# A change to a kernel

A Trainium2 kernel in raw Bass. Each change is traced through the code before it is run; then its result is given, and at the end why.

## The inputs

From the reference program:

~~~python
kernel_name = 'mk_seq_postln_d2_jaxref_r8_17a64d'
~~~

The reference program's inputs, by name, type and shape:

~~~text
L0_attn_x: float32 [8, 512, 128]
L0_attn_Wk: float32 [128, 128]
L0_attn_Wq: float32 [128, 128]
L0_attn_Wv: float32 [128, 128]
L0_attn_Wo: float32 [128, 128]
L0_attn_bo: float32 [128]
L0_attn_kln_g: float32 [8]
L0_attn_kln_b: float32 [8]
L0_attn_qln_g: float32 [8]
L0_attn_qln_b: float32 [8]
L0_ffn_gamma_x: float32 [128]
L0_ffn_gamma_slot: float32 [128]
L0_ffn_slot_embeds: float32 [8, 64, 128]
L0_ffn_w1: float32 [128, 512]
L0_ffn_w2: float32 [512, 128]
L1_attn_Wq: float32 [128, 128]
L1_attn_Wk: float32 [128, 128]
L1_attn_Wv: float32 [128, 128]
L1_attn_Wb: float32 [128, 16]
L1_attn_Wo: float32 [128, 128]
L1_attn_ln1: float32 [128]
L1_attn_ln2: float32 [128]
L1_attn_Wg: float32 [128, 512]
L1_attn_Wu: float32 [128, 512]
L1_attn_Wd: float32 [512, 128]
L1_ffn_w1_w: float32 [512, 128]
L1_ffn_w1_s: float32 [512]
L1_ffn_w2_w: float32 [512, 128]
L1_ffn_w2_s: float32 [512]
L1_ffn_h1_w: float32 [512, 512]
L1_ffn_h1_s: float32 [512]
L1_ffn_h2_w: float32 [512, 512]
L1_ffn_h2_s: float32 [512]
L1_ffn_w3_w: float32 [128, 512]
L1_ffn_w3_s: float32 [128]
~~~

## The kernel

This version passes the check below. Parts that the changes do not touch are left out, as marked.

~~~python
from contextlib import ExitStack
import numpy as np
import concourse.bass as bass
from concourse import mybir
F32 = mybir.dt.float32
F32R = mybir.dt.float32r
BF16 = mybir.dt.bfloat16
I32 = mybir.dt.int32
ALU = mybir.AluOpType
ACT = mybir.ActivationFunctionType
X = mybir.AxisListType.X
P = 128
B, S, D = 8, 512, 128
NT = S // P
NH, HD = 16, 8
NG = NH // 4
NE, NS = 8, 64
N = NE * NS
# ... lines 19 to 22 left out
TS = 64
# ... lines 24 to 26 left out
QUARTER = NC // 4
# ... lines 28 to 38 left out
CREDIT = 1
# ... lines 40 to 43 left out
        self.engine = dict(uses)
# ... lines 45 to 50 left out
    def bank(self, use):
        return self.banks[self.order.index(use) % len(self.banks)]
# ... lines 53 to 56 left out
    def wait_free(self, pe, use, i):
        k = self.order.index(use) - len(self.banks)
        if k >= 0:
            before = self.order[k]
            pe.wait_ge(self.taken[self.engine[before]], CREDIT + self.emptied(before, i))
        else:
            for e, n in self.total.items():
                if n:
                    pe.wait_ge(self.taken[e], CREDIT + i * n)
# ... lines 66 to 70 left out
    def bank(self, use):
        return self.place[use]
    def wait_free(self, pe, use, now, before):
        k = [u for _, u in self.seq].index(use)
        for part, index in ((self.seq[:k], now), (self.seq, before)):
            for h, u in reversed(part):
                if h in index and self.place[u] == self.place[use]:
                    pe.wait_ge(h.taken[h.engine[u]], CREDIT + h.emptied(u, index[h]))
                    return
class Order:
    def __init__(self, eng, done, per, i, first):
        self.eng, self.sem, self.base, self.n, self.first, self.per = eng, done, i * per, 0, first, per
# ... lines 83 to 97 left out
def build(nc, A, out, taps=None):
    ctx = ExitStack()
    with ctx:
        def sb(name, shape, dt=F32):
            return ctx.enter_context(nc.sbuf_tensor(name, shape, dt))
        def sem(name):
            return ctx.enter_context(nc.semaphore(name))
        ps = ctx.enter_context(nc.psum_tensor("ps", [P, 8, 512], F32))
# ... lines 106 to 118 left out
        bias_o = sb("bias_o", [P, D])
        qk_gb = sb("qk_gb", [P, 4])
        slot_T = sb("slot_T", [P, N])
        gamma_x = sb("gamma_x", [P, 1])
        gamma_s = sb("gamma_s", [P, 1])
        e_w = sb("e_w", [P, HID + HC * D])
        e_w1 = e_w[:, 0:HID]
        e_w2 = e_w[:, HID:HID + HC * D].rearrange("p (c d) -> p c d", c=HC)
        w_mix = sb("w_mix", [P, QW])
        w_o1 = sb("w_o1", [P, D])
        ln12 = sb("ln12", [P, 2])
        late = sb("late", [P, 14 * HID])
# ... lines 131 to 136 stand in the diff
        kr = sb("kr", [P, NG, S], F32R)
        hilo = sb("hilo", [P, 2, 2, S], F32R)
# ... lines 139 to 171 left out
        p_mix_late = cm.take(3 * HD, TS)
# ... lines 173 to 191 left out
        c1 = Carve()
# ... lines 193 to 201 left out
        v_aug = c1.take(NT, NH, 32)
# ... lines 203 to 224 left out
        slots = c1.take(N)
# ... lines 226 to 228 left out
        heads_sq = qk_sq.rearrange("p t (w d) -> p (t w) d", d=HD)
# ... lines 230 to 232 left out
        x1T = c1.take(S)
        x2T = c1.take(S)
# ... lines 235 to 240 left out
        c0 = Carve(moe_at)
# ... lines 242 to 249 left out
        c2 = Carve()
# ... lines 251 to 257 left out
        c2.at = prob_at
# ... lines 259 to 277 left out
        h1 = c2.take(4, D)
        y3 = c2.take(4, D)
        y4 = c2.take(4, D)
        x3 = [c2.take(4, D) for _ in range(2)]
        x3_T = c2.take(S)
        x4 = c2.take(4, D)
        gate = c2.take(2, S)
        up = c2.take(2, S)
        w_s = [c2.take(QUARTER * HD, CH, HD + 1) for _ in range(2)]
        k_u = [c2.take(QUARTER * HD, HD, CH + 1) for _ in range(2)]
        live = [tile[:, :, :, CH].rearrange("p (c v) d -> p c v d", v=HD) for tile in k_u]
        v_neg = [tile[:, :, :, HD].rearrange("p (c v) j -> p c v j", v=HD) for tile in w_s]
        st_both = slot_T[:, 256:256 + 64].rearrange("p (k a b) -> p k a b", k=2, a=8)
# ... lines 291 to 296 stand in the diff
        w_loaded = sem("w_loaded")
        consts = sem("consts")
# ... lines 299 to 306 left out
        f_ready, f_act, f_dve = sem("f_ready"), sem("f_act"), sem("f_dve")
# ... lines 308 to 314 left out
        rep_loaded = [sem("rep_loaded_low"), sem("rep_loaded_high")]
# ... lines 316 to 324 left out
        last_loaded, last_added = sem("last_loaded"), sem("last_added")
# ... lines 326 to 328 left out
        norms_done, x2_added = sem("norms_done"), sem("x2_added")
# ... lines 330 to 343 left out
        l_squared, l_kb = sem("l_squared"), sem("l_kb")
# ... lines 345 to 347 left out
        setup_pool = sem("setup_pool")
        counted = [g_ready, g_act, tail_done, scan_done, w_placed, v_negated, f_ready, f_act, f_dve, pv_ready, pv_act, v_placed, front_done, x_loaded, x_biased, t_ready, t_act, t_dve, n_ready, n_act, n_dve, moe_done, rec_done, qk_squared, qk_normed, split_done, *split_stored, *rep_loaded, *max_placed, k_ready, k_dve, s_ready, s_taken, p_ready, p_taken, p_causal, x1_ready, xr_ready, top_ready, inv_ready, x2_ready, proj_stored, x2_stored, m_ready, m_act, m_dve, pairs_made, l_squared, l_kb, norms_done, x2_added, h_done, a1_ready, a1_act, a1_dve, a2_ready, a2_act, a2_dve, gated1, gated2, qk_made, qkd_done, om_made, om_summed, ln3_done, ln4_done, hn_done, x3_ready, x4_ready, stored, dve_done, *sc_loaded, pre_loaded, pre_stored, wy_done, *x2_loaded, h_added, h_squared, o_stored, o_loaded, hist_kept, x1_done]
        F = Handoff(f_ready, {"act": f_act, "dve": f_dve}, [],
# ... lines 351 to 354 left out
        N1 = Handoff(n_ready, {"act": n_act, "dve": n_dve}, [],
                     [(f"pv{g}", "dve") for g in range(NG)] + [("aT", "act"), ("ao", "dve"), ("x1T", "act")])
        T = Handoff(t_ready, {"act": t_act, "dve": t_dve}, [],
# ... lines 358 to 361 left out
        TL = Handoff(m_ready, {"act": m_act, "dve": m_dve}, [],
# ... lines 363 to 365 left out
        G = Handoff(g_ready, {"act": g_act}, [], [("x2T", "act")] + [(f"c{t}", "act") for t in range(NT)])
# ... lines 367 to 389 left out
        PU = len(p_units) // NG
        XL = Handoff(s_ready, {"dve": s_taken}, [], [(f"x{k}", "dve") for k in range(NX)])
        XE = Handoff(s_ready, {"dve": s_taken}, [], [(f"e{k}", "dve") for k in range(NX)])
# ... lines 393 to 400 left out
        turns = [u for _, u in seq if u not in beside]
        pairs = Ring(None, seq, {**{u: 2 * (k % 2) for k, u in enumerate(turns)}, **{u: 6 for u in beside}})
        assert len(turns) % 2 == 0
        shared = [(F, "xT", 7), (T, "L0", 5), (T, "L1", 7), (T, "L2", 4), (F, "qkv0", 5), (XE, beside[0], 7), (F, "qkv1", 4),
                  (F, "qkv2", 5), (XE, beside[1], 7), (F, "qkv3", 4), (T, "L3", 5), (XE, beside[2], 7), (T, "M0", 4),
# ... lines 406 to 421 stand in the diff
            if R is N1 and use == "x1T" and isinstance(b, int) and b == B - 1:
                return border_x1T
            if R is G and isinstance(b, int) and b >= B - 2:
                return border_proj[b][use]
            return ring.bank(use) if use in ring.place else R.bank(use)
        def moe_of(b):
            return (TL, 0) if isinstance(b, int) and b == B - 1 else (T, b)
# ... lines 429 to 457 left out
        def _(sp):
            def load(dst, src, loaded=w_loaded, **kw):
                sp.dma_start(dst, src, **kw).then_inc(loaded, 16)
            def load_x(b, first=False):
                if not first:
                    sp.wait_ge(x_biased, CREDIT + b)
                    sp.wait_ge(f_ready, CREDIT + F.filled("xT", b - 1))
# ... lines 465 to 490 left out
            sp.wait_ge(setup_pool, 4)
# ... lines 492 to 494 left out
            def replicate(b):
                def store_part(j, c, part):
                    sp.dma_start((q_rep, k_rep)[j][:, c, :, :], hilo[:, j, part, :].bitcast(F32)).then_inc(split_stored[j], 16)
                sp.wait_ge(f_dve, CREDIT + F.emptied("qT", b))
                store_part(0, 0, 0)
                store_part(0, 1, 0)
                sp.wait_ge(f_dve, CREDIT + F.emptied("kT", b))
# ... lines 502 to 507 left out
            def load_half(b, half):
                if b > 0:
                    sp.wait_ge(p_ready, CREDIT + (b - 1) * len(p_units) + (half + 1) * (len(p_units) // 2))
                for j, dst in enumerate((qr, kr)):
                    sp.wait_ge(split_stored[j], CREDIT + (b + 1) * 48)
                    gs = slice(2 * half, 2 * half + 2)
                    sp.dma_start(dst[:, gs, :].bitcast(F32),
                                 (q_rep, k_rep)[j].rearrange("(g h) c d t -> (h c d) g t", g=NG)[:, gs, :]) \
                        .then_inc(rep_loaded[half], 16)
            def place_maxima(b, h):
                sp.wait_ge((f_dve, k_dve)[h], CREDIT + (F.emptied("nm0", b), K.emptied("nm1", b))[h])
# ... lines 519 to 521 left out
            def store(b):
                sp.wait_ge(g_act, CREDIT + (b + 1) * len(G.order))
# ... lines 524 to 552 left out
            def turn(b, kept, tail, x):
# ... lines 554 to 559 left out
                if tail is not None:
                    store(tail)
                    store_x2(tail)
# ... lines 563 to 565 left out
                if tail is not None:
                    load_heads(tail)
            sp.wait_ge(f_dve, CREDIT + F.emptied("qT", 0))
            for c, part in ((0, 0), (1, 0)):
                sp.dma_start(q_rep[:, c, :, :], hilo[:, 0, part, :].bitcast(F32)).then_inc(split_stored[0], 16)
            sp.wait_ge(split_done, CREDIT + 1)
# ... lines 572 to 577 stand in the diff
            load_x(1)
            place_maxima(0, 0)
            turn(0, None, None, 2)
# ... lines 581 to 674 left out
        def _(g):
            g.memset(ident[:, :], 0.0).then_inc(setup_pool, 1)
            g.memset(mask_qk[:, :], 0.0).then_inc(setup_pool, 1)
            g.memset(ones_zeros[:, 0, :], 0.0).then_inc(setup_pool, 1)
            g.memset(ones_zeros[:, 1, :], 1.0).then_inc(setup_pool, 1)
            g.wait_ge(setup_pool, 4)
            g.affine_select(out=ident[:, :], in_=ident[:, :], compare_op=ALU.not_equal, fill=1.0,
                            base=0, pattern=[[-1, P]], channel_multiplier=1).then_inc(setup_pool, 1)
            g.affine_select(out=mask_qk[:, :], in_=mask_qk[:, :], compare_op=ALU.is_ge, fill=MASK,
# ... lines 684 to 692 stand in the diff
                g.tensor_tensor(qk_sq, qk, qk, ALU.mult).then_inc(qk_squared, 1)
            def low_part(b, j):
                g.wait_ge(f_dve, CREDIT + F.emptied(("qT", "kT")[j], b))
                g.tensor_tensor(hilo[:, j, 1, :], qk_T[:, j, :], hilo[:, j, 0, :].bitcast(F32), ALU.subtract) \
                    .then_inc(split_done, 1)
            def place_v(b):
                g.wait_ge(pv_ready, CREDIT + b * len(V.order))
                g.tensor_tensor(v_aug[:, :, :, 0:HD], v_new.rearrange("p t (h d) -> p t h d", d=HD),
                                v_aug[:, :, :, HD:HD + 1].broadcast_to([P, NT, NH, HD]), ALU.mult).then_inc(v_placed, 1)
            def add_bias(b, first=False):
                g.wait_ge(x_loaded, CREDIT + (b + 1) * 16)
                if not first:
                    g.wait_ge(n_dve, CREDIT + N1.emptied("ao", b - 1))
                g.tensor_tensor(xbo, xb, bias_o[:, :].unsqueeze(1).broadcast_to([P, NT, D]), ALU.add) \
                    .then_inc(x_biased, 1)
            def causal(b, gg, jt):
                g.wait_ge(p_taken, CREDIT + b * len(p_units) + gg * PU + 2 * jt + 2)
                g.sem_inc(p_arrived, 1)
# ... lines 711 to 713 left out
            def squares_heads(b, front):
                mix, _ = mix_of(b)
                if beside_last(b):
                    g.wait_ge(last_loaded, 32)
                else:
                    g.wait_ge(pre_loaded, CREDIT + (b + 1) * 32)
                if front is not None:
                    g.wait_ge(f_ready, CREDIT + F.filled("kT", front))
                qk_p = mix[:, 0:2 * HD, :].rearrange("p (w d) t -> p w t d", w=2)
                g.tensor_tensor(heads_sq.rearrange("p (w t) d -> p w t d", w=2), qk_p, qk_p, ALU.mult).then_inc(l_squared, 1)
            def scale_heads(b):
                p = heads
                r_q, r_k = p.r[:, 0:TS], p.r[:, TS:2 * TS]
                g.wait_ge(norms_done, CREDIT + (b + 1) * DVE_NORMS)
# ... lines 728 to 736 left out
                g.tensor_tensor(p.kd, p_mix[:, HD:2 * HD, :], r_k.unsqueeze(1).broadcast_to([P, HD, TS]), ALU.mult).then_inc(l_kb, 1)
# ... lines 738 to 745 left out
            def add_combined(b):
                g.wait_ge(t_act, CREDIT + T.emptied("mo", b))
# ... lines 748 to 774 left out
            def last_slot():
                for gg in range(NG):
                    for jt in range(NT):
                        causal(B - 1, gg, jt)
# ... lines 779 to 791 stand in the diff
            slot(0, None, 1, None)
            slot(1, 0, 2, None)
# ... lines 794 to 797 left out
            def out_products(t, h, q, x3_first):
                cs = slice(q * QUARTER, (q + 1) * QUARTER)
                half, hs = q // 2, slice(q % 2 * QUARTER, (q % 2 + 1) * QUARTER)
# ... lines 801 to 822 left out
            def normalise_h(t, h):
                g.wait_ge(h_done, CREDIT + (t + 1) * DVE_H)
                g.tensor_tensor(hn, h1, st_h[:, 3, :].unsqueeze(2).broadcast_to([P, 4, D]), ALU.mult).then_inc(hn_done, 1)
                g.tensor_tensor(x2t[h], x2t[h], h1, ALU.add).then_inc(x2_added, 1)
# ... lines 827 to 856 left out
        def _(pe):
# ... lines 858 to 872 left out
            def fill(use, turn):
                ring.wait_free(pe, use, *turn)
# ... lines 875 to 883 left out
            def project_qkv(b, turn, t):
                pe.wait_ge(f_act, CREDIT + F.emptied("xT", b))
# ... lines 886 to 891 left out
            def scores_for_maxima(b, use, turn):
                k = int(use[1:])
                if k in (0, NX // 2):
                    pe.wait_ge(rep_loaded[k * 2 // NX], CREDIT + (b + 1) * 32)
                it, pr, gs = x_units[k]
                pairs.wait_free(pe, use, *turn)
                at = pairs.bank(use)
                if use in beside:
                    ring.wait_free(pe, use, *turn)
# ... lines 901 to 910 left out
                for bank in banks:
                    last = pe.matmul(bank[:, :, it * P:w], ident_b[:, :],
                                     mask_qk[:, :].unsqueeze(1).broadcast_to([P, len(gs), P]), start=False, stop=True)
                last.then_inc(s_ready, 1)
            def idle_matmuls(n, bank=6):
                for _ in range(n):
                    pe.matmul(ps[:, bank, :], ident_b[:, :], mask_qk[:, :].unsqueeze(1).broadcast_to([P, 4, P]),
                              start=True, stop=True)
            def transpose_maxima(b, turn, h):
                pe.wait_ge(s_taken, CREDIT + b * NX + (h + 1) * (NX // 2))
                transposes(f"nm{h}", turn, [neg_max[:, 8 * h:8 * h + 8, :].rearrange("p h t -> p (h t)")]) \
# ... lines 922 to 927 stand in the diff
                        q = 2 * pr + n
                        rows = slice(32 * q, 32 * q + 32)
                        last = pe.matmul(ps[:, pairs.bank(f"s{k}") + n, 0:S - jt * P], kr[rows, gg, jt * P:(jt + 1) * P],
                                         qr[rows, gg, jt * P:S], start=True, stop=True)
                    last.then_inc(p_ready, 1)
            def products(b, gg, jt):
# ... lines 934 to 937 left out
                pe.wait_ge(p_causal, CREDIT + b * NG * NT + gg * NT + jt + 1)
                bank = ps[:, V.bank(f"pvT{gg}"), :]
# ... lines 940 to 948 left out
            def transpose_att(b, turn):
                pe.wait_ge(n_dve, CREDIT + N1.emptied(f"pv{NG - 1}", b))
                transposes("aT", turn, [att[:, t, :] for t in range(NT)]).then_inc(n_ready, 1)
            def project_att(b, turn):
                pe.wait_ge(n_act, CREDIT + N1.emptied("aT", b))
# ... lines 954 to 958 left out
            def transpose_x1(b, turn):
                pe.wait_ge(xr_ready, CREDIT + b + 1)
                transposes("x1T", turn, [xr[:, t, :] for t in range(NT)]).then_inc(n_ready, 1)
            def token_logits(b, turn, t):
                if t == 0:
                    pe.wait_ge(n_act, CREDIT + N1.emptied("x1T", b))
# ... lines 965 to 969 left out
            def transpose_combine(b, turn, t):
                pe.wait_ge(t_act, CREDIT + T.emptied(f"L{t}", b))
                transposes(f"cT{t}", turn, [comb[:, t, c * P:(c + 1) * P] for c in range(4)]).then_inc(t_ready, 1)
            def transpose_dispatch(b, turn, c):
                pe.wait_ge(t_act, CREDIT + T.emptied(f"M{c}", b))
                transposes(f"dT{c}", turn, [disp_T[:, c, t * P:(t + 1) * P] for t in range(NT)]).then_inc(t_ready, 1)
            def gather_slots(b, turn):
                pe.wait_ge(t_dve, CREDIT + T.emptied("dT3", b))
# ... lines 978 to 983 left out
            def transpose_slots(b, turn):
                pe.wait_ge(t_act, CREDIT + T.emptied("sn", b))
                transposes("slots", turn, [slots_n[:, c, :] for c in range(4)]).then_inc(t_ready, 1)
            def expert_hidden(b, turn, c):
                pe.wait_ge(t_act, CREDIT + T.emptied("slots", b))
                pe.matmul(fill(f"h{c}", turn), e_w1[:, c * P:(c + 1) * P], slots, start=True, stop=True) \
                    .then_inc(t_ready, 1)
            def expert_out(b, turn, ns):
                pe.wait_ge(t_act, CREDIT + T.emptied(f"h{HC - 1}", b))
# ... lines 993 to 999 left out
            def combine(b, turn, ts):
                pe.wait_ge(t_act, CREDIT + T.emptied("pr", b))
# ... lines 1002 to 1008 left out
            def transpose_x2(b, turn):
                pe.wait_ge(x2_ready, CREDIT + b + 1)
                transposes("x2T", turn, [y_sq[:, t, :] for t in range(NT)]).then_inc(g_ready, 1)
            def project(b, turn, j):
                pe.wait_ge(g_act, CREDIT + G.emptied("x2T", b))
# ... lines 1014 to 1016 left out
            def slot(b, moe, front, tail, before, last=False):
# ... lines 1018 to 1021 left out
                def early():
                    nonlocal early_at
                    if b is not None:
                        if early_at == X_LATE:
                            idle_matmuls(1)
# ... lines 1027 to 1031 left out
                    token_logits(moe, turn, 0)
                    token_logits(moe, turn, 1)
                early()
# ... lines 1035 to 1041 stand in the diff
                        if b is not None and gg < NG:
# ... lines 1043 to 1059 stand in the diff
                            if (gg, jt) in ((0, 0), (0, 1)):
                                project_qkv(front, turn, 2 * jt + 1)
                            if (gg, jt) == Q_TURNED:
# ... lines 1063 to 1099 left out
                        if b is not None and (gg, jt) == (4, 1):
                            turn_products(b, turn, 2)
                        if b is not None and gg >= 1:
# ... lines 1103 to 1123 stand in the diff
                        idle_matmuls(40)
                    transpose_x2(tail, turn)
                if chain_only:
                    idle_matmuls(4, 0)
                if b is not None:
                    project_att(b, turn)
                if chain_only:
                    idle_matmuls(2, 0)
# ... lines 1132 to 1146 left out
                for end, piece in zip(UNITS_TO, pieces):
# ... lines 1148 to 1150 left out
                    if end == X_AT and b is not None:
                        if front is not None and not filled:
                            idle_matmuls(2)
# ... lines 1154 to 1156 left out
                    elif filled and front is not None:
                        idle_matmuls(2)
                maxima_to(X_LATE)
                if front is not None and not filled:
                    idle_matmuls(4)
# ... lines 1162 to 1175 stand in the diff
            idle_matmuls(30, 3)
# ... lines 1177 to 1183 stand in the diff
                    turn_weights(6, [raw_slot[:, j, :] for j in range(4)]).then_inc(slot_turned, 1)
                if k == NM_AT:
# ... lines 1186 to 1191 left out
            with pe.Fori(0, B - 4) as i:
                slot(i + 3, i + 2, i + 4, i + 1, {N1: i + 2, K: i + 2, XE: i + 2, AS: i + 2, T: i + 1, F: i + 3, XL: i + 3, G: i})
            turn = slot(B - 1, B - 2, None, B - 3,
                        {N1: B - 2, K: B - 2, XE: B - 2, AS: B - 2, T: B - 3, F: B - 1, XL: B - 1, G: B - 4}, True)
# ... lines 1196 to 1203 left out
            def late_slot_logits(c):
                pe.matmul(late_bank(f"M{c}"), slot_T[:, c * P:(c + 1) * P], x1T, start=True, stop=True).then_inc(m_ready, 1)
            def late_token_logits(t):
                pe.matmul(late_bank(f"L{t}"), x1T[:, t * P:(t + 1) * P], slot_T[:, :], start=True, stop=True).then_inc(m_ready, 1)
# ... lines 1208 to 1210 left out
            def late_hidden(c):
                pe.matmul(late_bank(f"h{c}"), e_w1[:, c * P:(c + 1) * P], slots, start=True, stop=True).then_inc(m_ready, 1)
# ... lines 1213 to 1284 left out
            taken(TL, "cT0")
            late_project(B - 2, 3)
            taken(TL, "cT1")
            for n in range(4):
                for c in range(HC):
                    r = pe.matmul(late_bank("pr")[:, n * P:(n + 1) * P], h_T_late[:, c, n * P:(n + 1) * P], e_w2[:, c, :],
                                  start=(c == 0), stop=(c == HC - 1))
            r.then_inc(m_ready, 1)
            taken(TL, "cT3")
            taken(TL, "pr")
            for t in range(NT):
                for n in range(4):
# ... lines 1297 to 1303 stand in the diff
                taken(G, ("x2T", "c0", "c1", "c2")[j], B - 2)
                late_project(B - 1, j)
            pe.wait_ge(t_act, CREDIT + (B - 1) * T.total["act"])
            pe.wait_ge(t_dve, CREDIT + (B - 1) * T.total["dve"])
            pe.wait_ge(m_act, CREDIT + TL.total["act"])
            pe.wait_ge(m_dve, CREDIT + TL.total["dve"])
            pe.wait_ge(n_act, CREDIT + B * N1.total["act"])
            pe.wait_ge(n_dve, CREDIT + B * N1.total["dve"])
            pe.wait_ge(g_act, CREDIT + B * len(G.order))
            def transposes2(use, turn, srcs):
                ring2.wait_free(pe, use, *turn)
                bank = ps[:, ring2.bank(use), :]
# ... lines 1316 to 1417 left out
        def _(act):
# ... lines 1419 to 1429 left out
            def take_xT(b):
                act.wait_ge(qk_normed, CREDIT + b)
                take(F, "xT", b, xT, lambda p: p).then_inc(f_act, 1)
            def take_qkv(b, t):
# ... lines 1434 to 1437 left out
                act.activation(v_new[:, t, :], ps[:, ring.bank(f"qkv{t}"), 2 * D:3 * D], ACT.Copy).then_inc(f_act, 1)
            def exponential(b, gg, jt, pr):
# ... lines 1440 to 1448 left out
                act.activation(prob[:, gg % 2, 2 * pr:2 * pr + 2, p_off[jt]:p_off[jt] + w],
                               ps[:, bank:bank + 2, 0:w], ACT.Exp).then_inc(p_taken, 1)
            def take_products(b, gg):
                if gg >= 2:
                    act.wait_ge(n_ready, CREDIT + N1.filled(f"pv{gg - 2}", b))
                else:
                    act.wait_ge(n_ready, CREDIT + b * len(N1.order))
                take(V, f"pvT{gg}", b, pv_T[:, gg % 2, :], lambda p: p).then_inc(pv_act, 1)
            def take_logits(b, n, t):
                j, dst = {"L": (0, comb), "M": (1, disp_T)}[n]
                R, _ = moe_of(b)
                act.wait_ge(top_ready, CREDIT + b * 8 + 4 * (j if R is T else 1 - j) + t + 1)
                take(R, f"{n}{t}", b, dst[:, t, :], lambda p: p, ACT.Exp, bias=neg_top[:, j, t:t + 1],
                     accum_out=z_sum[:, j, t:t + 1]).then_inc(R.taken["act"], 1)
            def take_combine(b, t):
                R, _ = moe_of(b)
                take(R, f"cT{t}", b, comb_T[:, :, t * P:(t + 1) * P],
                     lambda p: p.rearrange("p (c s) -> p c s", c=4)).then_inc(R.taken["act"], 1)
            def take_gathered(b):
                R, _ = moe_of(b)
# ... lines 1469 to 1473 left out
            def take_slots(b):
                R, _ = moe_of(b)
                take(R, "slots", b, slots, lambda p: p, ACT.Identity, scale=gamma_x[:, 0:1]).then_inc(R.taken["act"], 1)
            def take_hidden(b, c):
                R, _ = moe_of(b)
                take(R, f"h{c}", b, (h_T if R is T else h_T_late)[:, c, :], lambda p: p, ACT.Gelu).then_inc(R.taken["act"], 1)
            def take_expert_out(b):
                R, _ = moe_of(b)
                take(R, "pr", b, done_e, lambda p: p.rearrange("p (c s) -> p c s", c=4)).then_inc(R.taken["act"], 1)
# ... lines 1483 to 1489 left out
            def take_att(b):
                take(N1, "aT", b, act_T, lambda p: p).then_inc(n_act, 1)
            def take_x2(b):
                take(G, "x2T", b, x2T, lambda p: p).then_inc(g_act, 1)
            def take_projections(b):
                act.wait_ge(proj_stored, CREDIT + b * 32)
                for j in range(3):
                    take(G, f"c{j}", b, proj[:, j, :], lambda p: p, ACT.Silu).then_inc(g_act, 1)
                take(G, "c3", b, beta_s, lambda p: p[0:NH, :], ACT.Tanh, scale=0.5).then_inc(g_act, 1)
            def take_x1(b):
                take(N1, "x1T", b, x1T, lambda p: p).then_inc(n_act, 1)
# ... lines 1501 to 1564 left out
            act.wait_ge(setup_pool, 7)
# ... lines 1566 to 1570 left out
            act.wait_ge(f_dve, CREDIT + F.emptied("kT", 0))
            for c, part in ((0, 0), (2, 0)):
                act.dma_start(k_rep[:, c, :, :], hilo[:, 1, part, :].bitcast(F32)).then_inc(split_stored[1], 16)
            act.wait_ge(split_done, CREDIT + 2)
# ... lines 1575 to 1580 stand in the diff
            act.wait_ge(setup_pool, 8)
            slot(0, None, 1, None)
            slot(1, 0, 2, None)
# ... lines 1584 to 1591 left out
            def make_x2(b):
                act.wait_ge(bias_made, b - B + 4)
                act.wait_ge(x2_stored, CREDIT + b * 16)
                normed(x2, y_moe, st_e).then_inc(x2_made, 1)
            def square_heads(b):
                act.wait_ge(norms_done, CREDIT + b * DVE_NORMS)
                mix, _ = mix_of(b)
                act.activation(heads_sq.rearrange("p (w t) d -> p w t d", w=2),
                               mix[:, 0:2 * HD, :].rearrange("p (w d) t -> p w t d", w=2), ACT.Square).then_inc(l_squared, 1)
# ... lines 1601 to 1623 left out
            make_x2(B - 2)
            take_expert_out(B - 1)
            act.wait_ge(pre_loaded, CREDIT + (B - 2) * 32)
            square_heads(B - 2)
# ... lines 1628 to 1635 stand in the diff
            def take_gu(t, last, c):
                if c >= 2:
# ... lines 1638 to 1762 left out
        def _(v):
# ... lines 1764 to 1799 left out
            def centre_weights(o):
# ... lines 1801 to 1806 left out
                v.tensor_copy(w_qkv[:, 2 * D:3 * D], ps[:, 6, 2 * D:3 * D]).then_inc(att_taken, 1)
# ... lines 1808 to 1817 left out
            def finish_weights(o):
                v.wait_ge(slot_turned, 1)
                v.wait_ge(w_final, 1)
                v.tensor_scalar(slot_T[:, :], ps[:, 6, :], gamma_s[:, 0:1], None, ALU.mult).then_inc(slot_taken, 1)
# ... lines 1822 to 1827 left out
            def norms(b, between=None):
# ... lines 1829 to 1834 left out
                v.tensor_tensor(qk_n.rearrange("p t (g d) -> p (t g) d", d=HD),
                                qk.rearrange("p t (g d) -> p (t g) d", d=HD),
                                qk_r.unsqueeze(2).broadcast_to([P, P, HD]), ALU.mult).then_inc(qk_normed, 1)
# ... lines 1838 to 1847 left out
            def maximum(b, use):
                k = int(use[1:])
                it, pr, gs = x_units[k]
# ... lines 1851 to 1861 left out
            def start_finish(b):
                o = Order(v, tail_done, DVE_TAIL, b, CREDIT - (NT if isinstance(b, int) and b == B - 1 else 0))
                if not isinstance(b, int) or b < B - 1:
                    v.wait_ge(moe_done, CREDIT + b + 1)
                moments(o, y_moe, bn1, st_e, NT)
                return o
            def make_rms(b, o):
                s = st_e
                o.mark(v.tensor_scalar(s[:, 3, :], s[:, 2, :], 1.0 + 1e-6, RSQRT_SCALE * LN_EPS * 1e-6, ALU.mult, ALU.add))
                o.step(v.tensor_scalar(s[:, 2, :], s[:, 2, :], RSQRT_SCALE * LN_EPS, None, ALU.add))
                rsqrt(o, s[:, 4:6, :], s[:, 2:4, :], s[:, 6:8, :])
                v.wait_ge(g_ready, CREDIT + b * len(G.order))
                apply(o, y_sq, y_moe, s, s[:, 5, :]).then_inc(x2_ready, 1)
            def centre_root(s):
                v.scalar_tensor_tensor(s[:, 3, :], s[:, 0, :], -1.0, s[:, 4, :], ALU.mult, ALU.mult).then_inc(bias_made, 1)
            def make_x2(b, o):
                v.wait_ge(x2_stored, CREDIT + b * 16)
                o.step(apply(o, x2, y_moe, st_e, st_e[:, 4, :]))
                o.end('DVE_TAIL')
            def finish(b):
                o = start_finish(b)
                make_rms(b, o)
                make_x2(b, o)
            def top(b, n, t):
                R, _ = moe_of(b)
                v.tensor_reduce(neg_top[:, "LM".index(n), t:t + 1], arrived(R, f"{n}{t}", b), X, ALU.max, negate=True) \
                    .then_inc(top_ready, 1)
            def take_dispatch(b, c):
                R, _ = moe_of(b)
                v.tensor_copy(disp[:, :, c * P:(c + 1) * P],
                              arrived(R, f"dT{c}", b).rearrange("p (t n) -> p t n", t=NT)).then_inc(R.taken["dve"], 1)
            def attend(b, g):
                pv = arrived(N1, f"pv{g}", b).rearrange("p (t h d) -> p t h d", t=NT, h=4)
                v.reciprocal(rec, pv[:, :, :, HD]).then_inc(rec_done, 1)
                v.wait_ge(rec_done, CREDIT + b * NG + g + 1)
                if g == 0:
                    v.wait_ge(n_ready, CREDIT + b * len(N1.order))
# ... lines 1899 to 1901 left out
                v.wait_ge(n_dve, CREDIT + N1.emptied(f"pv{g}", b))
            def add_combined(b):
                v.wait_ge(t_act, CREDIT + T.emptied("mo", b))
                v.wait_ge(x1_ready, CREDIT + b + 1)
                v.tensor_tensor(y_moe, y_moe, x1, ALU.add).then_inc(moe_done, 1)
            def residual(b, moe, front):
# ... lines 1908 to 1919 left out
                v.tensor_tensor(y1, arrived(N1, "ao", b).rearrange("p (t d) -> p t d", d=D), xbo, ALU.add).then_inc(n_dve, 1)
                v.wait_ge(n_dve, CREDIT + N1.emptied("ao", b))
# ... lines 1922 to 1929 left out
                if moe is not None:
                    v.wait_ge(t_ready, CREDIT + T.filled("sn", moe))
# ... lines 1932 to 1938 left out
            def norms_heads(b):
                p, (_, beta) = heads_of(b), mix_of(b)
                o = Order(v, norms_done, DVE_NORMS, b, CREDIT)
                v.wait_ge(l_squared, CREDIT + b + 1)
# ... lines 1943 to 1965 left out
            def scale_heads(b):
                p, (mix, beta) = heads_of(b), mix_of(b)
                r_q, r_k = p.r[:, 0:TS], p.r[:, TS:2 * TS]
                v.wait_ge(norms_done, CREDIT + (b + 1) * DVE_NORMS)
# ... lines 1970 to 1980 left out
                v.tensor_tensor(p.kd, mix[:, HD:2 * HD, :], r_k.unsqueeze(1).broadcast_to([P, HD, TS]), ALU.mult).then_inc(l_kb, 1)
# ... lines 1982 to 2001 left out
            def slot(b, moe, front, tail, pre, folded):
# ... lines 2003 to 2041 left out
                if moe is not None:
                    v.wait_ge(t_act, CREDIT + T.emptied("M3", moe))
# ... lines 2044 to 2072 left out
            def last_slot():
                b, moe, tail = B - 1, B - 2, B - 3
# ... lines 2075 to 2098 left out
                v.wait_ge(t_act, CREDIT + T.emptied("M3", moe))
                v.reciprocal(z_inv, z_sum).then_inc(inv_ready, 1)
                sum_scores(B - 5)
                apply_x1(moe)
                norms_heads(B - 4)
# ... lines 2104 to 2111 stand in the diff
                fold = fold_of(B - 4)
                advance(*fold, 4)
                attend(b, 3)
# ... lines 2115 to 2118 left out
            def add_last():
                b = B - 1
                mo = arrived(TL, "mo", b)
                v.wait_ge(inv_ready, CREDIT + B + 1)
                v.wait_ge(x1_ready, CREDIT + b + 1)
                for t in range(NT):
                    r = v.scalar_tensor_tensor(y_moe[:, t, :], mo[:, t * D:(t + 1) * D], z_inv[:, 0, t:t + 1], x1[:, t, :],
                                               ALU.mult, ALU.add)
                    if t < NT - 1:
                        r.then_inc(last_added, 1)
# ... lines 2129 to 2134 stand in the diff
                products = score_products(B - 4)
                top(last, "M", 0)
# ... lines 2137 to 2143 left out
                v.wait_ge(m_act, CREDIT + TL.emptied("M3", 0))
# ... lines 2145 to 2163 left out
                v.wait_ge(m_act, CREDIT + TL.emptied("L3", 0))
# ... lines 2165 to 2168 left out
                make_rms(last, o)
# ... lines 2170 to 2172 left out
                scale_queries(b)
                advance(*fold_of(b), DVE_WY + 1)
# ... lines 2175 to 2180 stand in the diff
                scale_queries(last)
                for _ in score_products(last):
# ... lines 2183 to 2188 stand in the diff
            take_qk_T(0, 0)
            take_qk_T(0, 1)
            v.wait_ge(split_done, CREDIT + 1)
            v.wait_ge(f_dve, CREDIT + F.emptied("kT", 0))
            v.tensor_tensor(hilo[:, 1, 1, :], qk_T[:, 1, :], hilo[:, 1, 0, :].bitcast(F32), ALU.subtract).then_inc(split_done, 1)
            v.wait_ge(proj_turned, 1)
            v.tensor_copy(w_out[:, :], ps[:, 3, 0:D]).then_inc(proj_taken, 1)
# ... lines 2196 to 2216 left out
            def scan(t, h, o):
                v.wait_ge(sc_loaded[h], CREDIT + (t - h) * 16 + 48)
                kt = s_kd[h].rearrange("p d (c j) -> p c d j", j=CH)
                for c in range(NC):
                    half, at = c // QUARTER % 2, c % QUARTER
# ... lines 2222 to 2238 left out
            def sum_out(t, half, r):
                if half == 0:
                    v.wait_ge(o_stored, CREDIT + t * 16)
                v.wait_ge(om_made, CREDIT + t * 8 + 4 * half + r + 1)
# ... lines 2243 to 2245 left out
            def residual_h(t, h, meanwhile):
                v.wait_ge(x2_loaded[h], CREDIT + (t - h) * 16 + 32)
                v.tensor_tensor(h1, arrived2(A1, "wo", t).rearrange("p (b d) -> p b d", d=D), x2t[h], ALU.add).then_inc(h_added, 1)
# ... lines 2249 to 2331 left out
DVE_NORMS = 12
# ... lines 2333 to 2350 left out
~~~

## The check

Each version is built for the chip and then run in the instruction-level simulator with its race detector on. The run must end, and the outputs must be finite and agree with the reference within bounds. A version can fail by a data race, a semaphore race, a deadlock, NaN or inf, wrong values, a read of memory that it has not written, or a refusal by the build. The simulator fills memory that was never written with NaN and refuses most reads of bytes that still belong to an earlier tile.

## Change 1, to the kernel above

~~~diff
--- before.py
+++ after.py
@@ -131,6 +131,7 @@
         f_s = sb("f_s", [P, 4, HC])
         f_s3 = sb("f_s3", [P, 1])
         warm = sb("warm", [P, 1])
+        blank = sb("blank", [P, P], BF16)
         ARENA = 36736
         arena = sb("arena", [P, ARENA])
         qr = sb("qr", [P, NG, S], F32R)
@@ -291,6 +292,7 @@
         st_h, st4 = st_both[:, 0], st_both[:, 1]
         st3 = slot_T[:, 320:352].rearrange("p (a b) -> p a b", a=8)
         w_att, w_gb, w_first, w_proj = sem("w_att"), sem("w_gb"), sem("w_first"), sem("w_proj")
+        blanked = sem("blanked")
         proj_turned, proj_taken, gb_scaled = sem("proj_turned"), sem("proj_taken"), sem("gb_scaled")
         att_turned, slot_turned, att_taken, slot_taken = (
             sem("att_turned"), sem("slot_turned"), sem("att_taken"), sem("slot_taken"))
@@ -406,16 +408,16 @@
                   (T, "M1", 5), (XE, beside[3], 7), (T, "M2", 4), (T, "M3", 5)]
         shared += [(hand, use, (7, 5, 4)[k % 3]) for k, (hand, use) in enumerate([
             (K, "nm1"), (T, "cT0"), (T, "cT1"), (F, "qT"), (F, "kT"), (T, "cT2"), (T, "cT3"), (N1, "pv0"), (T, "dT0"),
-            (T, "dT1"), (T, "dT2"), (T, "dT3"), (T, "sn"), (N1, "pv1"), (T, "slots"), (N1, "pv2"), (T, "h0"), (N1, "pv3"),
-            (T, "h1"), (N1, "aT"), (T, "h2"), (T, "h3"), (G, "x2T"), (N1, "ao"), (G, "c0"), (G, "c1"), (G, "c2"), (G, "c3"),
-            (T, "pr"), (T, "mo"), (F, "nm0"), (N1, "x1T")])]
+            (T, "dT1"), (T, "dT2"), (T, "dT3"), (T, "sn"), (N1, "pv1"), (T, "slots"), (N1, "pv2"), (T, "h0"), (N1, "pv3")])]
+        shared += [(T, "h1", 7), (T, "h2", 5), (N1, "aT", 7), (T, "h3", 4), (G, "x2T", 5), (N1, "ao", 7), (G, "c0", 4), (G, "c1", 5),
+                   (G, "c2", 7), (G, "c3", 4), (T, "pr", 5), (T, "mo", 7), (F, "nm0", 4), (N1, "x1T", 5)]
         ring = Ring(None, [(hand, use) for hand, use, _ in shared], {use: bank for _, use, bank in shared})
         border = {(TL, use): bank for use, bank in (
-            ("M0", 0), ("M1", 1), ("M2", 2), ("M3", 3), ("dT0", 6), ("dT1", 7), ("dT2", 0), ("dT3", 1), ("L0", 2), ("sn", 5),
-            ("L1", 3), ("L2", 6), ("slots", 7), ("L3", 0), ("h0", 1), ("h1", 2), ("h2", 3), ("h3", 5), ("cT0", 4), ("cT1", 6),
-            ("cT2", 7), ("cT3", 0), ("pr", 6), ("mo", 7))}
+            ("M0", 0), ("M1", 1), ("M2", 2), ("M3", 3), ("dT0", 6), ("dT1", 4), ("dT2", 0), ("dT3", 1), ("L0", 2), ("sn", 5),
+            ("L1", 3), ("L2", 6), ("slots", 4), ("L3", 0), ("h0", 1), ("h1", 2), ("h2", 3), ("h3", 5), ("cT0", 7), ("cT1", 6),
+            ("cT2", 4), ("cT3", 0), ("pr", 6), ("mo", 4))}
         border_x1T = 6
-        border_proj = {B - 2: {"x2T": 1, "c0": 2, "c1": 3, "c2": 5, "c3": 4}, B - 1: {"x2T": 0, "c0": 1, "c1": 2, "c2": 3, "c3": 5}}
+        border_proj = {B - 2: {"x2T": 1, "c0": 2, "c1": 3, "c2": 5, "c3": 7}, B - 1: {"x2T": 0, "c0": 1, "c1": 2, "c2": 3, "c3": 5}}
         def bank_of(R, use, b):
             if R is TL:
                 return border[TL, use]
@@ -572,6 +574,8 @@
             sp.dma_start(q_rep[:, 2, :, :], hilo[:, 0, 1, :].bitcast(F32)).then_inc(split_stored[0], 16)
             sp.wait_ge(split_stored[0], CREDIT + 48)
             for half in range(2):
+                if half == 1:
+                    sp.wait_ge(rep_loaded[0], CREDIT + 32)
                 gs = slice(2 * half, 2 * half + 2)
                 sp.dma_start(qr[:, gs, :].bitcast(F32), q_rep.rearrange("(g h) c d t -> (h c d) g t", g=NG)[:, gs, :]) \
                     .then_inc(rep_loaded[half], 16)
@@ -684,9 +688,8 @@
                             base=0, pattern=[[-1, P]], channel_multiplier=1).then_inc(setup_pool, 1)
             g.wait_ge(setup_pool, 6)
             g.tensor_copy(ident_b[:, :], ident[:, :]).then_inc(setup_pool, 1)
-            for x in counted:
+            for x in counted[:len(counted) // 2]:
                 g.sem_inc(x, CREDIT)
-            g.memset(v_aug, 1.0).then_inc(setup_pool, 1)
             def squares(b):
                 g.wait_ge(f_act, CREDIT + F.emptied(f"qkv{NT - 1}", b))
                 g.wait_ge(qk_normed, CREDIT + b)
@@ -779,13 +782,14 @@
                         if (gg, jt) == (0, 1):
                             squares_heads(B - 4, None)
                 squares_heads(B - 3, None)
-            g.wait_ge(setup_pool, 8)
             g.wait_ge(qk_normed, CREDIT)
             for t in range(NT):
                 g.wait_ge(f_act, CREDIT + F.emptied(f"qkv{t}", 0))
                 last = g.tensor_tensor(qk_sq[:, t, :], qk[:, t, :], qk[:, t, :], ALU.mult)
             last.then_inc(qk_squared, 1)
+            g.memset(v_aug, 1.0).then_inc(setup_pool, 1)
             low_part(0, 0)
+            g.wait_ge(setup_pool, 8)
             place_v(0)
             g.wait_ge(w_first, W_FIRST * 16)
             add_bias(0, True)
@@ -922,6 +926,8 @@
                     .then_inc((f_ready, k_ready)[h], 1)
             def scores(b, gg, jt, turn):
                 for k in range(gg * PU + 2 * jt, gg * PU + 2 * jt + 2):
+                    if k == PU + 3:
+                        idle_matmuls(2, ring.bank("nm1"))
                     _, _, pr = p_units[k]
                     pairs.wait_free(pe, f"s{k}", *turn)
                     for n in range(2):
@@ -1035,7 +1041,7 @@
                 if moe is not None:
                     token_logits(moe, turn, 2)
                 if b is not None:
-                    idle_matmuls(2 if front is not None else 6)
+                    idle_matmuls(2)
                     pe.wait_ge(max_placed[0], CREDIT + (b + 1) * 32)
                 for gg in range(NG + 1):
                     for jt in range(NT):
@@ -1043,17 +1049,31 @@
                             if (gg, jt) == (2, 0):
                                 pe.wait_ge(max_placed[1], CREDIT + (b + 1) * 32)
                             if (gg, jt) == (1, 1):
-                                idle_matmuls(3, ring.bank("nm1"))
+                                idle_matmuls(5, ring.bank("nm1"))
                             scores(b, gg, jt, turn)
+                        if b is not None and (gg, jt) == (NG, 0):
+                            if moe is not None:
+                                expert_hidden(moe, turn, 0)
+                            else:
+                                ring.wait_free(pe, "h0", *turn)
+                                idle_matmuls(3, ring.bank("h0"))
                         if b is not None and (gg, jt) == (NG, 2):
-                            ring.wait_free(pe, "h0", *turn)
-                            idle_matmuls(2, ring.bank("h0"))
+                            if moe is not None:
+                                expert_hidden(moe, turn, 1)
+                            else:
+                                idle_matmuls(2, ring.bank("h0"))
                         if front is not None and (gg, jt) in ((0, 0), (0, 1)):
                             project_qkv(front, turn, 2 * jt)
                         if moe is not None and (gg, jt) == (0, 2):
                             token_logits(moe, turn, 3)
                         if moe is not None and (gg, jt) == (0, 3):
                             slot_logits(moe, turn, 1)
+                        if front is None and moe is not None and (gg, jt) == (0, 0):
+                            ring.wait_free(pe, "L3", *turn)
+                            idle_matmuls(4, ring.bank("L3"))
+                        if front is None and moe is not None and (gg, jt) == (0, 2):
+                            ring.wait_free(pe, "M0", *turn)
+                            idle_matmuls(5, ring.bank("M0"))
                         if gg == 0:
                             early()
                         if front is not None:
@@ -1103,21 +1123,17 @@
                             if (gg, jt) == (1, 0):
                                 pe.wait_ge(v_placed, CREDIT + b + 1)
                             products(b, gg - 1, jt)
-                if moe is not None:
-                    expert_hidden(moe, turn, 0)
                 chain_only = b is not None and moe is None and tail is None
-                if chain_only:
-                    idle_matmuls(4, 0)
                 if b is not None:
+                    idle_matmuls(4 if chain_only else 2, 0)
                     turn_products(b, turn, 3)
                 if chain_only:
                     idle_matmuls(4, 0)
                 if moe is not None:
-                    expert_hidden(moe, turn, 1)
+                    expert_hidden(moe, turn, 2)
                 if b is not None:
                     transpose_att(b, turn)
                 if moe is not None:
-                    expert_hidden(moe, turn, 2)
                     expert_hidden(moe, turn, 3)
                 if tail is not None:
                     if moe is None:
@@ -1162,14 +1178,22 @@
                 return now
             first = ({F: 0, XL: 0}, {})
             pe.wait_ge(setup_pool, 7)
+            def blank_matmuls(n, bank):
+                for _ in range(n):
+                    pe.matmul(ps[:, bank, :], blank[:, :], blank[:, :].unsqueeze(1).broadcast_to([P, 4, P]), start=True, stop=True)
+            pe.wait_ge(blanked, 1)
+            blank_matmuls(7, 1)
             pe.wait_ge(w_att, 3 * 16)
             turn_weights(6, [raw_w[:, j, :] for j in range(3)]).then_inc(att_turned, 1)
+            blank_matmuls(2, 1)
             transpose_x(0, first)
+            blank_matmuls(3, 1)
             pe.wait_ge(att_taken, 1)
             for t in range(NT):
                 project_qkv(0, first, t)
             pe.wait_ge(w_proj, 16)
             turn_weights(3, [raw_w[:, 3, :]]).then_inc(proj_turned, 1)
+            blank_matmuls(24, 1)
             transpose_qk(0, first, 0)
             transpose_qk(0, first, 1)
             pe.wait_ge(proj_taken, 1)
@@ -1177,7 +1201,7 @@
             pe.wait_ge(split_stored[1], CREDIT + 48)
             idle_matmuls(12, 3)
             for k in range(X_LATE):
-                idle_matmuls(2, 4)
+                idle_matmuls(2, 7)
                 scores_for_maxima(0, f"x{k}", first)
                 if k == 3:
                     pe.wait_ge(w_final, 1)
@@ -1297,7 +1321,7 @@
                     r = pe.matmul(late_bank("mo")[:, t * P:(t + 1) * P], comb_T[:, n, t * P:(t + 1) * P], done_e[:, n, :],
                                   start=(n == 0), stop=(n == 3))
             r.then_inc(m_ready, 1)
-            idle_matmuls(30, border_proj[B - 1]["x2T"])
+            idle_matmuls(42, border_proj[B - 1]["x2T"])
             late_turn_x2(B - 1)
             taken(G, "x2T", B - 1)
             for j in range(4):
@@ -1575,6 +1599,8 @@
             act.dma_start(k_rep[:, 1, :, :], hilo[:, 1, 1, :].bitcast(F32)).then_inc(split_stored[1], 16)
             act.wait_ge(split_stored[1], CREDIT + 48)
             for half in range(2):
+                if half == 1:
+                    act.wait_ge(rep_loaded[0], CREDIT + 32)
                 gs = slice(2 * half, 2 * half + 2)
                 act.dma_start(kr[:, gs, :].bitcast(F32), k_rep.rearrange("(g h) c d t -> (h c d) g t", g=NG)[:, gs, :]) \
                     .then_inc(rep_loaded[half], 16)
@@ -1628,8 +1654,6 @@
             take_x2(B - 1)
             take_projections(B - 1)
             make_x2(B - 1)
-            act.wait_ge(last_loaded, 64)
-            square_heads(B - 1)
             def take2(H, use, t, dst, src=lambda p: p, func=ACT.Copy, **kw):
                 act.wait_ge(H.ready, CREDIT + H.filled(use, t))
                 return act.activation(dst, src(ps[:, ring2.bank(use), :]), func, **kw)
@@ -2104,8 +2128,10 @@
                 attend(b, 0)
                 for c in range(4):
                     take_dispatch(moe, c)
-                finish(tail)
+                o = start_finish(tail)
+                make_rms(tail, o)
                 attend(b, 1)
+                make_x2(tail, o)
                 scale_heads(B - 4)
                 scale_queries(B - 4)
                 attend(b, 2)
@@ -2129,6 +2155,11 @@
                 r.then_inc(m_dve, 1)
                 v.wait_ge(last_added, NT - 1)
                 v.wait_ge(m_dve, CREDIT + TL.emptied("mo", 0))
+            def square_last():
+                v.wait_ge(last_loaded, 64)
+                v.wait_ge(norms_done, CREDIT + (B - 1) * DVE_NORMS)
+                qk_p = p_mix_late[:, 0:2 * HD, :].rearrange("p (w d) t -> p w t d", w=2)
+                v.tensor_tensor(heads_sq.rearrange("p (w t) d -> p w t d", w=2), qk_p, qk_p, ALU.mult).then_inc(l_squared, 1)
             def border_tokens(fold):
                 b, last = B - 2, B - 1
                 advance(*fold, DVE_WY + 1)
@@ -2175,6 +2206,7 @@
                 for _ in score_products(b):
                     pass
                 sum_scores(b)
+                square_last()
                 norms_heads(last)
                 scale_heads(last)
                 advance(*fold_of(last), DVE_WY + 1)
@@ -2183,6 +2215,9 @@
                     pass
                 sum_scores(last)
             o = Order(v, setup_dve, DVE_SETUP, 0, 0)
+            v.memset(blank[:, :], 0.0).then_inc(blanked, 1)
+            for x in counted[len(counted) // 2:]:
+                v.sem_inc(x, CREDIT)
             centre_weights(o)
             norms(0)
             v.wait_ge(gb_scaled, 1)
~~~

### Trace

**1. Hunks in order.**
- `blank` [P,P] BF16 and `blanked` are new.
- Ring banks from `h1` to `x1T` are relisted. `border` and `border_proj` swap banks 4 and 7.
- SP and ACT wait on `rep_loaded[0]` before half 1.
- `counted` is split between Pool and Vector. The `v_aug` memset and the wait for `setup_pool` 8 move later.
- PE: idle counts and banks change; `h0`, `h1`, `h2` issue earlier; blank matmuls go to bank 1; the X-loop idles go from bank 4 to 7.
- ACT's `square_heads(B - 1)` becomes Vector's `square_last`.
- Vector's `finish(tail)` in `last_slot` is opened around `attend(b, 1)`.

**2. `blank`.** Vector issues `v.memset(blank...).then_inc(blanked, 1)` first, and PE waits for `blanked` 1 before the first read. Size is 256 B per partition; the total cannot be formed from the printed lines. Both matmul operands are bf16 with 4*128 = 512 output columns, one bank, `start=True`. Bank 1 during setup: weights turn in 6 and 3, `xT` is in 7, qkv in 5/4/5/4, `qT` 7, `kT` 5. Bank 1 is first used by `x1` in pair 0-1, later in PE order, and the Trainium skill's TensorE page says matmuls complete in program order. No printed reader touches bank 1 before then.

**3. Credits.** Does a semaphore lose its credit, or can another increment stand in for it? The list, with two-element pairs, has 87 entries; the slices `[:43]` and `[43:]` cover each once for any length. Where no further increment of the semaphore can land before them, a wait for `CREDIT + n` needs the credit and all n producers. For zero-trip waits: `g.wait_ge(qk_normed, CREDIT)` is index 24, Pool's own credit. The second half starts at `x2_ready`; its zero-trip waits, such as `proj_stored` in `take_projections(0)`, come after ACT waited on `f_dve`, which Vector raises after its credit loop. The `proj_stored` DMA for b=0 comes after those projections. No substitute increment is found.

**4. `v_aug` memset.** `setup_pool` counts 4 memsets, 2 selects, 1 copy = 7, then this memset = 8. PE and ACT first wait for 7, which Pool reaches without them. Pool then needs `qk_normed` CREDIT and `f_act` for qkv, supplied by PE and ACT before ACT's wait for 8. `place_v(0)` reads the ones column only after `g.wait_ge(setup_pool, 8)`. `low_part(0, 0)` does not read `v_aug`. Any unseen Vector wait for 8 cannot be judged.

**5. `rep_loaded[0]` wait.** SP and ACT each post two half-0 and two half-1 DMAs in total: half 0 adds 16 from `qr` and 16 from `kr`, so 1+32. Each queue issues its half 0 before waiting, and neither half 0 needs the other's half 1. `split_done` 2 comes from Vector after Pool's 1. No cycle.

**6. Ring banks.** `wait_free` looks back for the last user of the same bank, so PE's order must follow the list per bank.
- Bank 5: `pv1`, `h0`, `h2`, `x2T`, `c1`, `pr`, `x1T`.
- Bank 7: `pv2`, `h1`, `aT`, `ao`, `c2`, `mo`.
- Bank 4: `pv3`, `h3`, `c0`, `c3`, `nm0`.

PE now issues `h0` at (4,0), `pv2` at (4,1), `h1` at (4,2), then `pv3`, `h2`, `aT`, `h3`. Every bank sequence agrees. `h1` waits for `attend(b, 2)`; that needs only `pv2` and earlier work, and scores end at (3,3), so exponentials and causal steps are not held back by it. `aT` waits for ACT's `h1`, `h2` for its `h0`; each was issued before.

**7. `h0` at (4,0).** `expert_hidden` waits for `slots`. Is `transpose_slots` issued earlier? Its call is among the left-out lines. The list puts it before `pv2`, but on a different bank, so this does not fix the place. No printed line shows a cycle.

**8. Without a moe.** For b=0, `ring.wait_free(pe, "h0", *turn)` reaches `pv1` on bank 5, then 3 idles, then 2 more at (4,2). Between them only `pv2` on bank 7 intervenes. Bank 5 stays free.

**9. Last slot's idles.** For `L3` at (0,0), with no front, bank 5's last user is `L0`, whose emptying is awaited; ordinary slots wait for it at the same place through `qkv0`. For `M0` at (0,2), bank 4's last user is `L2`. Could `M0` already be in the bank? T's ready counts demand `L3`, `M0`, `M1`; `L3` is issued just above at (0,2), and no `M0` call stands between. The idle precedes `M0`.

**10. Other idles.** k == PU+3 is 8+3 = 11, the second unit of (1,1). It reuses bank 7 just after the five idles there, with only unit 10's pair between. Bank 0 after the loop: products (3,3) wait for all 16 `p_causal`, which follow all 32 `p_taken`, so no score remains unread; the x units come later in PE order.

**11. X loop in bank 7.** `transpose_qk(0, ..., 0)` used bank 7. PE waits for `split_stored[1]` 48, which follows `f_dve` for `kT`, hence also `qT`. The x units with the name `x{k}` sit in pairs 0 and 2; bank 6-7 belongs to the `beside` units, which are XE names. `nm0` is now in 4, so idling in 4 would have destroyed it; 7 avoids that.

**12. Border.** The old ring ended with bank 7 holding `c3` and bank 4 holding `mo`; now 4 holds `c3` and 7 holds `mo`. Every border entry formerly 7 (`dT1`, `slots`, `cT2`, `mo`) is 4, and those formerly 4 (`cT0`, `c3` of B-2) are 7. This is one exact exchange, so the reuse chains keep their waits. 42 idles in bank 0 change only a count.

**13. `square_last`.** `l_squared` reaches 1+7 by `square_heads(B - 2)` and 1+8 here, matching `norms_heads(B-1)`. The moved waits `last_loaded` 64 and `norms_done` CREDIT+7*12 both survive, so the old `heads_sq` reads have finished and the increments are ordered. It names `p_mix_late` where ACT used `mix_of(b)`; that mapping is left out, yet `last_loaded` guards this tile's load in both. Two equal SBUF inputs are legal for `tensor_tensor`.

**14. `finish` split.** `make_x2(tail, o)` reads `y_moe` and `st_e`. `attend(b, 1)` uses `rec`, `pv1` and its own counts, and `Order` keeps the tail's counts. PE's `pv1` needs nothing from `make_x2`.

**15. Weighing.** No fault follows from printed lines. The riskiest access is the earlier hidden-layer fill into reused banks, closed by `wait_free` with the relisted order. The remaining doubt is the unseen place of `transpose_slots`, which would give a hang. The forecast is a pass.

Verdict before the run: it passes the check (chance of passing: 77 in 100).

### Result

The version passed the check. It also gave the right result on a Trainium2 chip.

## Why change 1 passed

A near version failed with a data race:

~~~text
PsumBankConflict: PSUM bank conflict (core 0): DVE READ(ps) and the earlier PE WRITE(ps) both use PSUM bank 4, partitions 0-31, and nothing orders them: the earlier instruction is PE instruction #209 and engine DVE is only synchronized with PE instructions through #199.
Prior Instruction I-1761 :  PE Matmult out=[dt.float32@ps_set+2048:[[4096, 128], [1, 512]]] in=[dt.bfloat16@mask_qk_set:[[128, 128], [0, 4], [1, 128]], dt.bfloat16@ident_b_set:[[128, 128], [1, 128]]] start_tensor_calc=True stop_tensor_calc=True tile_size=(128, 128) tile_position=(0, 0) 
[cut]
~~~

From that version to this one:

~~~diff
--- before.py
+++ after.py
@@ -1202,5 +1202,5 @@
             idle_matmuls(12, 3)
             for k in range(X_LATE):
-                idle_matmuls(2, 4)
+                idle_matmuls(2, 7)
                 scores_for_maxima(0, f"x{k}", first)
                 if k == 3:
~~~

The easiest place to break was the idle bank in the first maxima loop. The old list gave `nm0` entry 30, so `(7, 5, 4)[30 % 3]` put it in bank 7 and `idle_matmuls(2, 4)` stayed clear of it. The change writes `(F, "nm0", 4)`; the same hunk set therefore moves the idles to `idle_matmuls(2, 7)`.

The near version differs in that line alone. Its message names a PE write at `ps_set+2048`, which is 4*512 and so bank 4, from `ident_b` and `mask_qk`, the operands of `idle_matmuls`. The DVE read is likely that of `nm0`, turned at `NM_AT` inside the loop; the message does not name the tile. DVE was ordered with PE only through #199, and the idle was #209. `idle_matmuls` itself waits for nothing and increments nothing, so only PE's other waits and increments can order an idle with a reader, and the message finds none for this one.

Bank 7 is free there: its last printed user, `qT`, was emptied before `split_stored[1]` reached `CREDIT + 48`, and the x units sit in pairs 0 and 2. The rule that two engines may not meet unordered in one bank and quadrant comes from the Trainium skill's PSUM page and the message.

The trace in hindsight. The forecast was right. Step 11 decided it: it put `nm0` in bank 4, said idles there would clash, and closed bank 7 by the `split_stored[1]` wait. One count is false as worded: step 5 says SP and ACT each post two half-0 and two half-1 DMAs, but each posts one of each, two of each together; its total of 1+32 stands. Step 8's "only `pv2`" holds for the ring's tiles alone, since `products(b, 3, 0)` and `products(b, 3, 1)` also run between those idles. No conclusion of the trace is false. Recounted: 87 credits, taking each starred list as a pair, cut at 43 with `x2_ready` first in the second half; bank orders for 5, 7 and 4; 7 then 8 for `setup_pool`; 84 for `norms_done`. Steps 2 and 11 rest on the left-out `seq` for the pair order, and steps 4, 7 and 13 name left-out lines. The pass settles step 7's doubt about a hang over `transpose_slots`, and step 4's about a Vector wait for 8. Step 15 ranked the hidden-layer fill as riskiest, while the near failure lay in the loop idles.

To carry over. When a change moves tiles between PSUM banks, look up every filler matmul with a literal bank number and check that no tile now living in that bank can be read while the filler writes.
